# A change to a kernel

A Trainium2 kernel in Tile for eight cores. Each change is traced through the code before it is run; then its result is given, and at the end why.

## The inputs

From the reference program:

~~~python
kernel_name = 'mk_flamingo_gated_d1_seqx_r4_2a2c68'
~~~

The reference program's inputs, by name, type and shape, before any split over the cores:

~~~text
x: bfloat16 [4, 1024, 256]
ctx_1024: bfloat16 [4, 77, 256]
g_xattn: bfloat16 [1]
g_ffn: bfloat16 [1]
L0_xattn_W_q: bfloat16 [256, 256]
L0_xattn_b_q: bfloat16 [256]
L0_xattn_W_k: bfloat16 [256, 256]
L0_xattn_b_k: bfloat16 [256]
L0_xattn_W_v: bfloat16 [256, 256]
L0_xattn_b_v: bfloat16 [256]
L0_xattn_W_o: bfloat16 [256, 256]
L0_xattn_b_o: bfloat16 [256]
L0_ffn_ln_g: bfloat16 [256]
L0_ffn_ln_b: bfloat16 [256]
L0_ffn_Wr: bfloat16 [256, 7]
L0_ffn_W1: bfloat16 [7, 256, 1024]
L0_ffn_W3: bfloat16 [7, 256, 1024]
L0_ffn_W2: bfloat16 [7, 1024, 256]
L0_ffn_W1s: bfloat16 [256, 1024]
L0_ffn_W3s: bfloat16 [256, 1024]
L0_ffn_W2s: bfloat16 [1024, 256]
~~~

## The kernel

This version passes the check below.

~~~python
from concourse import mybir
from concourse.replica_groups import get_cc_xor_peer_info
import concourse.bass as bass
F32 = mybir.dt.float32
F16 = mybir.dt.float16
BF = mybir.dt.bfloat16
FR = mybir.dt.float32r
U32 = mybir.dt.uint32
AF = mybir.ActivationFunctionType
ALU = mybir.AluOpType
AX = mybir.AxisListType
B, S, D, T = 4, 1024, 256, 77
TP = 78
H, E, FF = 16, 7, 1024
CAPACITY = 732
EARLY = 5
EPS = 1e-5
GROUP = [list(range(8))]
NF = 2 * B * E
ET = mybir.EngineType
MANUAL = {ET.PE, ET.DVE, ET.Activation}
def input_shard_spec():
    return {}
def kernel(tc, ins, outs):
    nc = tc.nc
    out = outs[0]
    V, A, P, PE, SP = nc.vector, nc.scalar, nc.gpsimd, nc.tensor, nc.sync
    pid = nc.partition_id()
    with tc.sbuf_pool(name="const", bufs=1) as cp, tc.sbuf_pool(name="wts", bufs=1) as wp, tc.psum_pool(
        name="ps", bufs=1
    ) as ps:
        def bank(tag, dt=F32):
            return ps.tile([128, 512 if dt == F32 else 1024], dt, tag=tag, name="ps" + tag, bufs=2)
        def xbank(dt=F32):
            return bank("X", dt)
        ap_ctx = tc.sbuf_pool(name="attn", bufs=1)
        ap = ap_ctx.__enter__()
        order = tc.manual_schedule(engines=MANUAL | {ET.SP, ET.Pool})
        order.__enter__()
        xt = cp.tile([128, B, D], BF, name="xt")
        xv = ins["x"][:].rearrange("b (p c) d -> p b c d", c=8)
        ctx_sb = ap.tile([T, B, D], BF, name="ctx_sb")
        w_sb = {}
        for n in ("W_k", "W_q", "W_v", "W_o"):
            w_sb[n] = ap.tile([128, 2, D], BF, name=n)
        def load_w(n, q=SP):
            q.dma_start(out=w_sb[n][:], in_=ins["L0_xattn_" + n][:].rearrange("(k p) i -> p k i", p=128))
        brow = ap.tile([1, 2, H, 32], BF, name="brow")
        V.memset(brow[:, :, :, 16:32], 0.0)
        V.memset(brow[:, 0, :, 16:17], -4.0)
        rows = ap.tile([1, 4, D], BF, name="rows")
        gs = ap.tile([1, 2], BF, name="gs")
        idb = cp.tile([128, 128], BF, name="idb")
        P.memset(idb[:], 0.0)
        P.affine_select(out=idb[:], in_=idb[:], pattern=[[-1, 128]], base=0, channel_multiplier=1,
                        compare_op=ALU.not_equal, fill=1.0)
        A.preload_act_table_set("exp_and_others")
        A.dma_start(out=ctx_sb[:], in_=ins["ctx_1024"][:].rearrange("b t d -> t b d"))
        load_w("W_k", A)
        for b in (0, 2):
            SP.dma_start(out=xt[:, b : b + 2].unsqueeze(2), in_=xv[:, b : b + 2, bass.ds(pid, 1), :])
        load_w("W_q")
        SP.dma_start(out=brow[:, 0, :, 0:16], in_=ins["L0_xattn_b_k"][:].rearrange("(o h d) -> o h d", o=1, d=16))
        SP.dma_start(out=brow[:, 1, :, 0:16], in_=ins["L0_xattn_b_q"][:].rearrange("(o h d) -> o h d", o=1, d=16))
        load_w("W_v")
        load_w("W_o")
        SP.dma_start(out=rows[:, 2, :], in_=ins["L0_ffn_ln_g"][:].unsqueeze(0))
        SP.dma_start(out=rows[:, 3, :], in_=ins["L0_ffn_ln_b"][:].unsqueeze(0))
        SP.dma_start(out=rows[:, 0, :], in_=ins["L0_xattn_b_v"][:].unsqueeze(0))
        SP.dma_start(out=gs[:, 0:1], in_=ins["g_xattn"][:].unsqueeze(0))
        SP.dma_start(out=gs[:, 1:2], in_=ins["g_ffn"][:].unsqueeze(0))
        SP.dma_start(out=rows[:, 1, :], in_=ins["L0_xattn_b_o"][:].unsqueeze(0))
        wr_sb = ap.tile([128, 2, E], BF, name="wr_sb")
        SP.dma_start(out=wr_sb[:], in_=ins["L0_ffn_Wr"].rearrange("(k p) e -> p k e", p=128))
        w1s = wp.tile([128, 2, FF], BF, name="w1s")
        w3s = wp.tile([128, 2, FF], BF, name="w3s")
        w2s = wp.tile([128, 8, D], BF, name="w2s")
        SP.dma_start(out=w1s[:], in_=ins["L0_ffn_W1s"].rearrange("(k p) f -> p k f", p=128))
        SP.dma_start(out=w3s[:], in_=ins["L0_ffn_W3s"].rearrange("(k p) f -> p k f", p=128))
        SP.dma_start(out=w2s[:], in_=ins["L0_ffn_W2s"].rearrange("(k p) d -> p k d", p=128))
        w1, w3, w2 = [], [], []
        def load_expert(e, pool):
            t = pool[:, e - EARLY] if e >= EARLY else pool.tile([128, 6, FF], BF, name=f"we_{e}")
            t1, t3, t2 = t[:, 0:2], t[:, 2:4], t[:, 4:6].rearrange("p k (c d) -> p (k c) d", d=D)
            SP.dma_start(out=t1, in_=ins["L0_ffn_W1"][e].rearrange("(k p) f -> p k f", p=128))
            SP.dma_start(out=t3, in_=ins["L0_ffn_W3"][e].rearrange("(k p) f -> p k f", p=128))
            SP.dma_start(out=t2, in_=ins["L0_ffn_W2"][e].rearrange("(k p) d -> p k d", p=128))
            w1.append(t1)
            w3.append(t3)
            w2.append(t2)
        for e in range(EARLY):
            load_expert(e, wp)
        hm = ap.tile([128, 4], F32, name="hm")
        P.memset(hm[:], 0.25)
        P.affine_select(out=hm[:], in_=hm[:], pattern=[[-32, 4]], base=0, channel_multiplier=1, compare_op=ALU.is_ge, fill=0.0)
        P.affine_select(out=hm[:], in_=hm[:], pattern=[[32, 4]], base=31, channel_multiplier=-1, compare_op=ALU.is_ge, fill=0.0)
        hmb = hm[:].unsqueeze(2).to_broadcast([128, 4, TP])
        mhalf = cp.tile([128, 2], F32, name="mhalf")
        P.memset(mhalf[:], -0.5)
        ones = cp.tile([128, 128], BF, name="ones")
        V.memset(ones[:], 1.0)
        wkT = ap.tile([128, 2, H, 32], BF, name="wkT")
        V.memset(wkT[:, :, :, 16:32], 0.0)
        wqT = ap.tile([128, 2, H, 32], FR, name="wqT")
        V.memset(wqT[:, :, :, 16:32].bitcast(F32), 0.0)
        ctxT = ap.tile([128, 2, B, TP], BF, name="ctxT")
        V.memset(ctxT[:, :, :, T:TP], 0.0)
        mps = [ap.tile([128, H, 32], F16, name=f"mp{i}") for i in range(2)]
        for m in mps:
            V.memset(m[:], 0.0)
        zrow = cp.tile([1, 512], BF, name="zrow")
        V.memset(zrow[:], 0.0)
        idf = cp.tile([128, 128], F32, name="idf")
        idh = cp.tile([128, 128], F16, name="idh")
        V.tensor_copy(idf[:], idb[:])
        V.tensor_copy(idh[:], idb[:])
        every = [cp.tile([128, 8, D], BF, name=f"every{b}") for b in range(B)]
        vh = ap.tile([T, B, H, 17], F16, name="vh")
        P.memset(vh[:, :, :, 16:17], 1.0)
        P.memset(every[0][:].bitcast(F32), 0.0)
        def transpose_w(n, p):
            for k in range(2):
                for o in range(2):
                    PE.transpose(p[:, k * 256 + o * 128 : k * 256 + o * 128 + 128],
                                 w_sb[n][:, o, k * 128 : k * 128 + 128], idb[:])
        def keep_warm(n, at=None):
            p = live[at] if at else bank("B")
            for _ in range(n):
                PE.matmul(p[:, 256:384], ones[:], ones[:], start=True, stop=True)
        live = {}
        keep_warm(17)
        cps = xbank(BF)
        cpv = cps[:, 0 : 2 * B * TP].rearrange("p (k b t) -> p k b t", k=2, b=B)
        for k in range(2):
            for b in range(B):
                PE.transpose(cpv[:, k, b, 0:T], ctx_sb[:, b, k * 128 : k * 128 + 128], idb[0:T, 0:T])
        for k in range(2):
            A.activation(ctxT[:, k, :, 0:T], cpv[:, k, :, 0:T], AF.Copy)
        p = xbank(BF)
        transpose_w("W_k", p)
        A.activation(wkT[:].rearrange("p k h d -> p (k h) d")[:, :, 0:16],
                     p[:, 0:512].rearrange("p (h d) -> p h d", d=16), AF.Copy)
        one = ones[0:1, 0:1]
        cv = cp.tile([128, 16], F32, name="cv")
        gz = cp.tile([128, 2], F32, name="gz")
        tg = cp.tile([128, 2], F32, name="tg")
        def biases():
            cvp = live["biases"] = bank("Y")
            for i in range(2):
                for c in range(4):
                    PE.matmul(cvp[:, 4 * i + c : 4 * i + c + 1], brow[:, i, 4 * c : 4 * c + 4, :].rearrange("o h d -> o (h d)"),
                              one, start=True, stop=True)
            A.activation(cv[:, 0:8], cvp[:, 0:8], AF.Copy)
        def queries_w():
            p = xbank(BF)
            keep_warm(5)
            transpose_w("W_q", p)
            A.activation(wqT[:].rearrange("p k h d -> p (k h) d")[:, :, 0:16],
                         p[:, 0:512].rearrange("p (h d) -> p h d", d=16), AF.Copy)
        KA = ap.tile([128, 4, B, TP], F32, name="KA")
        KAb = [ap.tile([128, 4, 4, TP], FR, name=f"KAb{b}", tag="KAb", bufs=3) for b in range(3)]
        kps = {}
        def key_mm(c):
            kp = kps[c] = bank("AB"[c % 2])
            for k in range(2):
                PE.matmul(kp[:, 0 : B * TP], wkT[:, k, 4 * c : 4 * c + 4, :].rearrange("p h d -> p (h d)"),
                          ctxT[:, k].rearrange("p b t -> p (b t)"), start=(k == 0), stop=(k == 1))
        def key_act(c):
            A.activation(KA[:, c].rearrange("p b t -> p (b t)"), kps[c][:, 0 : B * TP], AF.Identity, bias=cv[:, c : c + 1])
        def key_dve(c):
            V.scalar_tensor_tensor(KAb[0][:, c], kps[c][:, 0:TP].unsqueeze(1).to_broadcast([128, 4, TP]), cv[:, c : c + 1], hmb,
                                   op0=ALU.add, op1=ALU.mult)
        wvT = ap.tile([128, 2, D], BF, name="wvT")
        woT = ap.tile([128, 2, D], FR, name="woT")
        def values_w():
            p = xbank(BF)
            transpose_w("W_v", p)
            A.activation(wvT[:].rearrange("p k d -> p (k d)"), p[:, 0:512], AF.Copy)
        st = ap.tile([128, B, 6], F32, name="st")
        mv = ap.tile([128, B, 2], F32, name="mv")
        rstd = ap.tile([128, B], F32, name="rstd")
        xn = ap.tile([128, B, D], F32, name="xn")
        xnT = ap.tile([128, 2, 512], FR, name="xnT")
        QA = ap.tile([128, 4, 512], FR, name="QA")
        def stats(hf):
            for b in (2 * hf, 2 * hf + 1):
                V.bn_stats(st[:, b], xt[:, b])
        def spread(hf):
            for b in (2 * hf, 2 * hf + 1):
                V.bn_aggr(mv[:, b], st[:, b])
            bs = slice(2 * hf, 2 * hf + 2)
            V.tensor_scalar(rstd[:, bs], mv[:, bs, 1], EPS, None, op0=ALU.add)
            P.tensor_tensor(rstd[:, bs], rstd[:, bs], mhalf[:], op=ALU.pow)
        def normed(*bs):
            for b in bs:
                V.tensor_scalar(xn[:, b], xt[:, b], mv[:, b, 0:1], rstd[:, b : b + 1], op0=ALU.subtract, op1=ALU.mult)
        def normedT(hf):
            hs = slice(256 * hf, 256 * hf + 256)
            two = [xbank(), xbank()]
            for b in (2 * hf, 2 * hf + 1):
                for k in range(2):
                    PE.transpose(two[k][:, (b % 2) * 128 : (b % 2) * 128 + 128], xn[:, b, k * 128 : k * 128 + 128], idf[:])
            A.activation(xnT[:, 0, hs], two[0][:, 0:256], AF.Copy)
            V.tensor_copy(xnT[:, 1, hs], two[1][:, 0:256])
        def queries_mm(hf):
            hs = slice(256 * hf, 256 * hf + 256)
            for c2 in range(2):
                qp = live["q", hf, c2] = xbank()
                for c in (2 * c2, 2 * c2 + 1):
                    for k in range(2):
                        PE.matmul(qp[:, (c % 2) * 256 : (c % 2) * 256 + 256],
                                  wqT[:, k, 4 * c : 4 * c + 4, :].rearrange("p h d -> p (h d)"), xnT[:, k, hs],
                                  start=(k == 0), stop=(k == 1))
        def queries_out(hf):
            hs = slice(256 * hf, 256 * hf + 256)
            for c in range(4):
                src = live["q", hf, c // 2][:, (c % 2) * 256 : (c % 2) * 256 + 256]
                if hf and c < 2:
                    V.tensor_scalar(QA[:, c, hs], src, cv[:, 4 + c : 5 + c], None, op0=ALU.add)
                else:
                    A.activation(QA[:, c, hs], src, AF.Identity, bias=cv[:, 4 + c : 5 + c])
        def columns():
            p = live["columns"] = bank("Y")
            for i, r in enumerate((2, 3, 0)):
                for k in range(2):
                    PE.matmul(p[:, 2 * i + k : 2 * i + k + 1], rows[:, r, 128 * k : 128 * k + 128], one, start=True, stop=True)
            PE.matmul(p[:, 6:8], ones[0:1, :], gs[:], start=True, stop=True)
            A.activation(cv[:, 8:16], p[:, 0:8], AF.Copy)
            A.activation(gz[:], p[:, 0:2], AF.Copy, scale=(1.0 + EPS) ** -0.5)
            A.activation(tg[:], cv[:, 14:16], AF.Tanh)
        def values(b2):
            vp = xbank() if b2 else bank("Y")
            for b in (2 * b2, 2 * b2 + 1):
                for k in range(2):
                    PE.matmul(vp[0:T, (b % 2) * 256 : (b % 2) * 256 + 256], ctxT[:, k, b, 0:T], wvT[:, k],
                              start=(k == 0), stop=(k == 1))
            vv = vp[0:T, :].rearrange("p (b h d) -> p (b h) d", b=2, d=16)
            vhv = vh[:, 2 * b2 : 2 * b2 + 2].rearrange("p b h d -> p (b h) d")[:, :, 0:16]
            A.activation(vhv, vv, AF.Copy)
        bvB = ap.tile([128, 2, 128], FR, name="bvB")
        xb = wqT[:].rearrange("p k h d -> p (k h d)").bitcast(F32).rearrange("p (b d) -> p b d", b=B)
        bias_sb = ap.tile([128, D], F32, name="bias_sb")
        def prep_wo():
            p = xbank(BF)
            transpose_w("W_o", p)
            A.activation(woT[:].rearrange("p k d -> p (k d)"), p[:, 0:512], AF.Copy)
        def prep_o():
            p = live["bo"] = xbank()
            for k in range(2):
                PE.matmul(p[:, 0:D], bvB[:, k], woT[:, k], start=(k == 0), stop=False)
            PE.matmul(p[:, 0:D], ones[0:1, :], rows[:, 1, :], start=False, stop=True)
        def prep_x():
            A.activation(bias_sb[:], live["bo"][:, 0:D], AF.Copy, scale=tg[:, 0:1])
            for b in range(B):
                P.tensor_tensor(xb[:, b], xt[:, b], bias_sb[:], op=ALU.add)
        gwr = ap.tile([128, 2, 8], F32, name="gwr")
        g12 = ap.tile([128, 2, 16], FR, name="g12")
        bB = ap.tile([128, 2, 128], BF, name="bB")
        br8 = ap.tile([128, 8], F32, name="br8")
        iota = cp.tile([128, 128], BF, name="iota")
        slot1 = cp.tile([128, 1], F32, name="slot1")
        iota7 = cp.tile([128, E], F32, name="iota7")
        tri = cp.tile([128, 128], BF, name="tri")
        ramp = cp.tile([128, 16], BF, name="ramp")
        below = cp.tile([128, 8], BF, name="below")
        tb = cp.tile([128, 8, 128], BF, name="tb")
        def prep_pool():
            P.tensor_copy(bvB[:], cv[:, 12:14].unsqueeze(2).to_broadcast([128, 2, 128]))
            P.memset(gwr[:], 0.0)
            P.iota(iota7[:], pattern=[[1, E]], base=0, channel_multiplier=0, allow_small_or_imprecise_dtypes=True)
            for k in range(2):
                P.tensor_scalar(gwr[:, k, 0:E], wr_sb[:, k], gz[:, k : k + 1], None, op0=ALU.mult)
            P.tensor_copy(g12[:, :, 0:8], gwr[:])
            P.tensor_tensor(g12[:, :, 8:16], gwr[:], g12[:, :, 0:8].bitcast(F32), op=ALU.subtract)
            P.tensor_copy(bB[:], cv[:, 10:12].unsqueeze(2).to_broadcast([128, 2, 128]))
        def prep_router():
            p = xbank()
            for k in range(2):
                PE.matmul(p[:, 0:E], bB[:, k], wr_sb[:, k], start=(k == 0), stop=(k == 1))
            V.memset(br8[:, E:8], -1e30)
            V.tensor_copy(br8[:, 0:E], p[:, 0:E])
        def prep_positions():
            P.iota(slot1[:], pattern=[[0, 1]], base=1, channel_multiplier=1, allow_small_or_imprecise_dtypes=True)
            P.memset(tri[:], 1.0)
            P.affine_select(out=tri[:], in_=tri[:], pattern=[[1, 128]], base=0, channel_multiplier=-1,
                            compare_op=ALU.is_gt, fill=0.0)
            P.iota(iota[:], pattern=[[1, 128]], base=1, channel_multiplier=0, allow_small_or_imprecise_dtypes=True)
            P.memset(ramp[:, 0:8], 1.0)
            P.memset(ramp[:, 8:16], 0.0)
            P.tensor_copy(below[:], ramp[:, bass.ds(8 - pid, 8)])
        def prep_blocks(c0, c1):
            P.tensor_tensor(tb[:, c0:c1], idb[:].unsqueeze(1).to_broadcast([128, c1 - c0, 128]),
                            below[:, c0:c1].unsqueeze(2).to_broadcast([128, c1 - c0, 128]), op=ALU.mult)
        X1 = cp.tile([128, B, D], F32, name="X1")
        st2 = ap.tile([128, B, 6], F32, name="st2")
        mv2 = ap.tile([128, B, 2], F32, name="mv2")
        rstd2 = ap.tile([128, B], F32, name="rstd2")
        nmr = ap.tile([128, B], F32, name="nmr")
        zb = cp.tile([128, B, D], BF, name="zb")
        hT = cp.tile([128, 2, 512], BF, name="hT")
        lg = ap.tile([128, B, 8], F32, name="lg")
        top = cp.tile([128, B, 8], F32, name="top")
        tix = ap.tile([128, B, 8], U32, name="tix")
        oh = cp.tile([128, 2, B, E], BF, name="oh")
        def s1_mm(b, c, tag="A"):
            p = live["s1", b, c] = bank(tag)
            PE.matmul(p[:, 0 : 4 * TP], QA[:, c, 128 * b : 128 * b + 128], KAb[b][:, c].rearrange("p i t -> p (i t)"),
                      start=True, stop=True)
        def s1_max(b, c):
            with nc.allow_low_precision(reason="the max is rounded to float16"):
                V.tensor_reduce(mps[b % 2][:, 4 * c : 4 * c + 4, 16],
                                live["s1", b, c][:, 0 : 4 * TP].rearrange("p (i t) -> p i t", t=TP)[:, :, 0:T],
                                axis=AX.X, op=ALU.max)
        def s1(b, r):
            for c in (2 * r, 2 * r + 1):
                s1_mm(b, c)
                s1_max(b, c)
        def mt(b, r):
            if r == 0:
                live["mt", b] = bank("Y", F16)
                live["q2", b] = ap.tile([128, 4, 128], FR, name="q2", tag="q2", bufs=2)
                live["PT", b] = ap.tile([T, 4, 4, 128], F16, name="PT", tag="PT", bufs=2)
            p, q2 = live["mt", b], live["q2", b]
            for c in (2 * r, 2 * r + 1):
                PE.transpose(p[:, 128 * c : 128 * c + 128], mps[b % 2][:, 4 * c : 4 * c + 4, :].rearrange("p h d -> p (h d)"), idh[:])
            cs = slice(2 * r, 2 * r + 2)
            V.tensor_tensor(q2[:, cs], p[:, 256 * r : 256 * r + 256].rearrange("p (c t) -> p c t", c=2),
                            QA[:, cs, 128 * b : 128 * b + 128].bitcast(F32), op=ALU.add)
        def s2(b, r):
            q2, PT = live["q2", b], live["PT", b]
            for c in (2 * r, 2 * r + 1):
                p = bank("B")
                for i in range(4):
                    PE.matmul(p[0:T, 128 * i : 128 * i + 128], KAb[b][:, c, i, 0:T], q2[:, c, :], start=True, stop=True)
                A.activation(PT[:, c].rearrange("p i t -> p (i t)"), p[0:T], AF.Exp)
        def pv(b, r):
            PT = live["PT", b]
            if r == 0:
                live["pv", b] = bank("Y")
            for h in range(8 * r, 8 * r + 8):
                PE.matmul(live["pv", b][:, 17 * h : 17 * h + 17], PT[:, h // 4, h % 4, :], vh[:, b, h, :], start=True, stop=True)
        def norm1(b):
            n = live["pv", b][:, 0 : 16 * 17].rearrange("p (h d) -> p h d", d=17)
            live["rec", b] = rec = ap.tile([128, H], F32, name="rec", tag="rec", bufs=2)
            V.reciprocal(rec[:], n[:, :, 16])
        def norm2(b):
            n = live["pv", b][:, 0 : 16 * 17].rearrange("p (h d) -> p h d", d=17)
            live["at", b] = at = ap.tile([128, H, 16], F32, name="at", tag="at", bufs=2)
            V.tensor_tensor(at[:], n[:, :, 0:16], live["rec", b][:].unsqueeze(2).to_broadcast([128, H, 16]), op=ALU.mult)
        def norm(b):
            norm1(b)
            norm2(b)
        def trans(b, on_act=True):
            at = live["at", b]
            p = bank("Y") if b == 3 else xbank()
            for k in range(2):
                PE.transpose(p[:, 128 * k : 128 * k + 128], at[:, 8 * k : 8 * k + 8].rearrange("p h d -> p (h d)"), idf[:])
            aT = ap.tile([128, 2, 128], FR, name="aT", tag="aT", bufs=2)
            aTf = aT[:].rearrange("p k t -> p (k t)")
            if on_act:
                A.activation(aTf, p[:, 0:256], AF.Copy)
            else:
                V.tensor_copy(aTf, p[:, 0:256])
            live["aT", b] = aT
        def proj_mm(b):
            aT = live["aT", b]
            p = live["proj", b] = xbank() if b == 0 else bank("A" if b == 1 else "Y")
            for k in range(2):
                PE.matmul(p[:, 0:D], aT[:, k], woT[:, k], start=(k == 0), stop=(k == 1))
        def x1(b):
            V.scalar_tensor_tensor(X1[:, b], live["proj", b][:, 0:D], tg[:, 0:1], xb[:, b], op0=ALU.mult, op1=ALU.add)
        def bn(b):
            V.bn_stats(st2[:, b], X1[:, b])
        def aggr(b):
            V.bn_aggr(mv2[:, b], st2[:, b])
        def power(b, n=1):
            V.tensor_scalar(rstd2[:, b : b + n], mv2[:, b : b + n, 1], EPS * EPS / (1.0 + EPS), None, op0=ALU.add)
            P.tensor_tensor(rstd2[:, b : b + n], rstd2[:, b : b + n], mhalf[:, 0:n], op=ALU.pow)
        def proj_out(b):
            x1(b)
            bn(b)
            aggr(b)
            power(b)
        def zed(b):
            z = xn[:, b]
            V.tensor_scalar(z, X1[:, b], mv2[:, b, 0:1], rstd2[:, b : b + 1], op0=ALU.subtract, op1=ALU.mult)
            live["z", b] = z
        def copied(b):
            A.activation(zb[:, b], live["z", b], AF.Copy)
        def zedT(b, on_act=True):
            z = live["z", b]
            p = xbank()
            for k in range(2):
                PE.transpose(p[:, 128 * k : 128 * k + 128], z[:, 128 * k : 128 * k + 128], idf[:])
            z1 = xnT[:, :, 128 * b : 128 * b + 128]
            pk = p[:, 0:256].rearrange("p (k t) -> p k t", k=2)
            if on_act:
                A.activation(z1, pk, AF.Copy)
            else:
                V.tensor_copy(z1, pk)
            live["zp", b] = p, z1
        def rest(b):
            p, z1 = live["zp", b]
            z2 = ap.tile([128, 2, 128], FR, name="z2", tag="z2", bufs=3)
            V.tensor_tensor(z2[:], p[:, 0:256].rearrange("p (k t) -> p k t", k=2), z1.bitcast(F32), op=ALU.subtract)
            live["zz", b] = z1, z2
        def hT_of(b, on_act=False, ks=(0, 1)):
            p, z1 = live["zp", b]
            for k in ks:
                if on_act:
                    A.activation(hT[:, k, 128 * b : 128 * b + 128], z1[:, k].bitcast(F32), AF.Identity, scale=gz[:, k : k + 1],
                                 bias=cv[:, 10 + k : 11 + k])
                    continue
                P.tensor_scalar(hT[:, k, 128 * b : 128 * b + 128], z1[:, k].bitcast(F32), gz[:, k : k + 1], cv[:, 10 + k : 11 + k],
                                op0=ALU.mult, op1=ALU.add)
        def route(b, n=0):
            z1, z2 = live["zz", b]
            lgp = bank("Y")
            for k in range(2):
                PE.matmul(lgp[:, 0:16], z1[:, k], g12[:, k], start=(k == 0), stop=False, skip_group_check=True)
                fill(n)
            for k in range(2):
                PE.matmul(lgp[:, 0:8], z2[:, k], g12[:, k, 0:8], start=False, stop=(k == 1), skip_group_check=True)
                if k == 0:
                    fill(n)
            live["lgp", b] = lgp
        def lg1(b):
            V.tensor_tensor(lg[:, b], live["lgp", b][:, 0:8], br8[:], op=ALU.add)
        def lg2(b):
            V.tensor_tensor(lg[:, b], live["lgp", b][:, 8:16], lg[:, b], op=ALU.add)
        def topk(*bs):
            for b in bs:
                V.max(top[:, b], lg[:, b])
            for b in bs:
                V.max_index(tix[:, b], top[:, b], lg[:, b])
            for b in bs:
                V.tensor_tensor(oh[:, :, b, :], tix[:, b, 0:2].unsqueeze(2).to_broadcast([128, 2, E]),
                                iota7[:].unsqueeze(1).to_broadcast([128, 2, E]), op=ALU.is_equal)
        stats(0)
        spread(0)
        P.memset(every[1][:].bitcast(F32), 0.0)
        def keys(b):
            if b == 3:
                KAb.append(ap.tile([128, 4, 4, TP], FR, name="KAb3", tag="KAb", bufs=3))
            for c in range(4):
                P.tensor_tensor(KAb[b][:, c], KA[:, c, b].unsqueeze(1).to_broadcast([128, 4, TP]), hmb, op=ALU.mult)
        us = cp.tile([128, 8, 512], BF, name="us")
        late = []
        def products(n, eng=None):
            for _ in range(n):
                dst, a, b = late.pop(0)
                (eng or P).tensor_tensor(dst, a, b, op=ALU.mult)
        todo = [(b, j, part, i, k) for b in range(B) for j in range(2) for part in range(2) for i in range(4) for k in range(2)]
        def fill(n):
            for _ in range(n):
                b, j, part, i, k = todo.pop(0)
                if part == i == k == 0:
                    tag = "AB"[j]
                    live["sh", b, j] = bank(tag), bank(tag)
                p, w, f = live["sh", b, j][part], (w1s, w3s)[part], 4 * j + i
                PE.matmul(p[:, 128 * i : 128 * i + 128], w[:, k, f * 128 : f * 128 + 128],
                          hT[:, k, 128 * b : 128 * b + 128], start=(k == 0), stop=(k == 1))
        def fill_to(b, j):
            while todo and todo[0][:2] <= (b, j):
                fill(1)
        def sh_act(b, j, on_pool=False):
            fill_to(b, j)
            pa, pb = live["sh", b, j]
            sg = cp.tile([128, 512], BF, name="sg", tag="sg", bufs=4)
            A.activation(sg[:], pa[:], AF.Silu)
            dst, sgv = us[:, 4 * j : 4 * j + 4, 128 * b : 128 * b + 128], sg[:].rearrange("p (f t) -> p f t", f=4)
            if on_pool:
                sv = cp.tile([128, 512], BF, name="sv", tag="sv", bufs=4)
                A.activation(sv[:], pb[:], AF.Copy)
                late.append((dst, sgv, sv[:].rearrange("p (f t) -> p f t", f=4)))
            else:
                V.tensor_tensor(dst, sgv, pb[:].rearrange("p (f t) -> p f t", f=4), op=ALU.mult)
        def sh_down(b):
            live["shd", b] = acc = bank("Y")[:, 0:D]
            for f in range(8):
                PE.matmul(acc, us[:, f, b * 128 : b * 128 + 128], w2s[:, f], start=(f == 0), stop=(f == 7))
        def sh_add(b):
            V.scalar_tensor_tensor(X1[:, b], live["shd", b], tg[:, 1:2], X1[:, b], op0=ALU.mult, op1=ALU.add)
        queries_w()
        for c in range(2):
            key_mm(c)
        biases()
        key_act(0)
        stats(1)
        normed(0, 1)
        spread(1)
        normedT(0)
        key_act(1)
        key_dve(0)
        key_mm(2)
        key_mm(3)
        key_act(2)
        key_act(3)
        keys(1)
        keys(2)
        for c in (1, 2, 3):
            key_dve(c)
        queries_mm(0)
        keep_warm(8, "biases")
        queries_out(0)
        s1_mm(0, 0)
        s1_mm(0, 1)
        keep_warm(3, "biases")
        s1_mm(0, 2, "B")
        keep_warm(3, "biases")
        s1_mm(0, 3, "B")
        for c in range(3):
            s1_max(0, c)
        values_w()
        mt(0, 0)
        s1_mm(1, 0)
        s1_mm(1, 1)
        s1_max(0, 3)
        s2(0, 0)
        s1_max(1, 0)
        mt(0, 1)
        columns()
        prep_wo()
        s1_max(1, 1)
        normed(2)
        normed(3)
        prep_pool()
        for t in every[2:4]:
            P.memset(t[:].bitcast(F32), 0.0)
        prep_positions()
        values(0)
        s2(0, 1)
        mt(1, 0)
        normedT(1)
        s1(1, 1)
        queries_mm(1)
        s2(1, 0)
        queries_out(1)
        mt(1, 1)
        keys(3)
        s1(2, 0)
        prep_o()
        s2(1, 1)
        mt(2, 0)
        s1(2, 1)
        pv(0, 0)
        pv(0, 1)
        norm(0)
        prep_x()
        s2(2, 0)
        mt(2, 1)
        s1(3, 0)
        trans(0)
        s2(2, 1)
        mt(3, 0)
        s1(3, 1)
        proj_mm(0)
        pv(1, 0)
        pv(1, 1)
        s2(3, 0)
        x1(0)
        norm1(1)
        mt(3, 1)
        values(1)
        bn(0)
        norm2(1)
        aggr(0)
        power(0)
        prep_blocks(0, 5)
        s2(3, 1)
        A.preload_act_table_set("silu_and_others")
        trans(1, False)
        pv(2, 0)
        pv(2, 1)
        norm1(2)
        proj_mm(1)
        zed(0)
        norm2(2)
        pv(3, 0)
        x1(1)
        zedT(0)
        pv(3, 1)
        trans(2)
        keep_warm(8)
        hT_of(0, True, (1,))
        hT_of(0, False, (0,))
        bn(1)
        norm1(3)
        aggr(1)
        power(1)
        norm2(3)
        proj_mm(2)
        prep_blocks(5, 8)
        rest(0)
        fill(6)
        trans(3)
        x1(2)
        zed(1)
        fill(6)
        zedT(1)
        bn(2)
        proj_mm(3)
        fill(4)
        sh_act(0, 0, True)
        aggr(2)
        power(2)
        hT_of(1)
        x1(3)
        bn(3)
        prep_router()
        route(0, 2)
        zed(2)
        aggr(3)
        rest(1)
        power(3)
        fill(10)
        sh_act(0, 1, True)
        zedT(2, False)
        hT_of(2)
        fill(6)
        route(1, 2)
        zed(3)
        rest(2)
        for b in (0, 1):
            lg1(b)
        for b in (0, 1):
            lg2(b)
        fill(4)
        sh_act(1, 0, True)
        fill(4)
        zedT(3, False)
        hT_of(3)
        fill(6)
        route(2, 2)
        rest(3)
        sh_act(1, 1, True)
        fill(4)
        route(3, 2)
        topk(0, 1)
        products(1)
        fill_to(2, 0)
        for b in (2, 3):
            lg1(b)
        for b in (2, 3):
            lg2(b)
        topk(2, 3)
        gate = cp.tile([128, 2, B], F32, name="gate")
        gd = cp.tile([128, B], F32, name="gd")
        V.tensor_tensor(gd[:], top[:, :, 0], top[:, :, 1], op=ALU.subtract)
        products(1, V)
        sh_act(2, 0)
        A.activation(gd[:], gd[:], AF.Tanh, scale=0.5)
        V.tensor_scalar(gate[:, 0], gd[:], 0.5, 0.5, op0=ALU.mult, op1=ALU.add)
        V.tensor_scalar(gate[:, 1], gd[:], -0.5, 0.5, op0=ALU.mult, op1=ALU.add)
        fill_to(2, 1)
        for b in range(B):
            copied(b)
        oa = cp.tile([128, 8, NF], BF, name="oa")
        ohf = oh[:].rearrange("p k b e -> p (k b e)")
        with tc.collective(replica_groups=GROUP, shared_outs=[oa[:]], sems=1) as cc:
            (recv,) = cc.sems
            cc.remote_dma_broadcast_einops(oa[:], ohf, remote_sem=recv, repeat="R p f -> S p R f")
            cc.wait_inc(recv, 16, acquire=[oa[:]])
        ap_ctx.__exit__(None, None, None)
        fp_ctx = tc.sbuf_pool(name="ffn", bufs=1, reuse_waits="tile")
        fp = fp_ctx.__enter__()
        order.__exit__(None, None, None)
        cnt = fp.tile([128, NF], BF, name="cnt")
        def counts():
            with nc.allow_low_precision(reason="small integers"):
                V.tensor_reduce(cnt[:], oa[:].rearrange("p c f -> p f c"), axis=AX.X, op=ALU.add)
        kp2 = fp.tile([128, 2, B, E], BF, name="kp2")
        kk = fp.tile([128, B, E], BF, name="kk")
        kkf = kk[:].rearrange("p b e -> p (b e)")
        loc = fp.tile([128, B, E], F32, name="loc")
        def ranks_mm():
            live["pp"] = pp = xbank()
            for c in range(8):
                PE.matmul(pp[:, 0:NF], tb[:, c], oa[:, c], start=(c == 0), stop=False, skip_group_check=True)
        def ranks_mm2():
            pp = live["pp"]
            PE.matmul(pp[:, 0:NF], tri[:], cnt[:], start=False, stop=False, skip_group_check=True)
            for s in range(1, 8):
                PE.matmul(pp[:, E * s : NF], ones[:], cnt[:, 0 : NF - E * s], start=False, stop=(s == 7), skip_group_check=True)
        def kept():
            V.scalar_tensor_tensor(kp2[:].rearrange("p k b e -> p (k b e)"), live["pp"][:, 0:NF], float(CAPACITY), ohf,
                                   op0=ALU.is_lt, op1=ALU.mult)
            V.tensor_tensor(kk[:], kp2[:, 0], kp2[:, 1], op=ALU.add)
        def local_mm():
            live["lp"] = lp = xbank()
            PE.matmul(lp[:, 0 : B * E], tri[:], kkf, start=True, stop=False, skip_group_check=True)
            for s in range(1, 4):
                PE.matmul(lp[:, E * s : B * E], ones[:], kkf[:, 0 : (B - s) * E], start=False, stop=(s == 3), skip_group_check=True)
        def local():
            V.scalar_tensor_tensor(loc[:].rearrange("p b e -> p (b e)"), live["lp"][:, 0 : B * E], 1.0, kkf,
                                   op0=ALU.add, op1=ALU.mult)
        lgs = fp.tile([128, E, 2, B], BF, name="lgs")
        lgT = fp.tile([2 * B * E, 128], BF, name="lgT")
        lgD = tc.dram_tile([2 * B * E, 128], BF, name="lgD")
        lgB = fp.tile([128, E, 2, 512], BF, name="lgB")
        def slot_gates():
            gk2 = fp.tile([128, 2, B, E], F32, name="gk2")
            P.tensor_copy(lgs[:, :, 0, :], loc[:].rearrange("p b e -> p e b"))
            P.tensor_tensor(gk2[:], kp2[:], gate[:].unsqueeze(3).to_broadcast([128, 2, B, E]), op=ALU.mult)
            P.tensor_tensor(lgs[:, :, 1, :], gk2[:, 0].rearrange("p b e -> p e b"), gk2[:, 1].rearrange("p b e -> p e b"), op=ALU.add)
        def slots_mm():
            p = xbank(BF)
            PE.transpose(p[0 : 2 * B * E, 0:128], lgs[:].rearrange("p e g b -> p (e g b)"), idb[:])
            A.activation(lgT[:], p[0 : 2 * B * E, 0:128], AF.Copy)
            SP.dma_start(out=lgD, in_=lgT[:])
            for e0, e1 in ((0, 3), (3, 7)):
                SP.dma_start(out=lgB[:, e0:e1].rearrange("p e g t -> p (e g t)"),
                             in_=lgD[e0 * 2 * B : e1 * 2 * B, :].rearrange("r t -> (r t)").partition_broadcast(128))
        def back(e):
            V.scalar_tensor_tensor(dT[:, e], lgB[:, e, 0], slot1[:], lgB[:, e, 1], op0=ALU.is_equal, op1=ALU.mult)
        def silu_mul(dst, pa, pb):
            sg = fp.tile([128, 512], BF, name="sg", tag="sg", bufs=3)
            A.activation(sg[:], pa, AF.Silu)
            V.tensor_tensor(dst, sg[:], pb, op=ALU.mult)
        dm = fp.tile([128, B, E, 128], BF, name="dm")
        dT = fp.tile([128, E, 512], BF, name="dT")
        he = fp.tile([128, 2, E, 128], BF, name="he")
        def onehots(e):
            V.tensor_tensor(dm[:, :, e, :], iota[:].unsqueeze(1).to_broadcast([128, B, 128]),
                            loc[:, :, e].unsqueeze(2).to_broadcast([128, B, 128]), op=ALU.is_equal)
        def dispatch(e0, n):
            p = xbank()
            for k in range(2):
                for b in range(B):
                    PE.matmul(p[:, 256 * k : 256 * k + n * 128], zb[:, b, k * 128 : k * 128 + 128],
                              dm[:, b, e0 : e0 + n, :].rearrange("p e c -> p (e c)"), start=(b == 0), stop=(b == B - 1))
            for k in range(2):
                dst, src = he[:, k, e0 : e0 + n, :].rearrange("p e c -> p (e c)"), p[:, 256 * k : 256 * k + n * 128]
                if e0 == 0 and k == 0:
                    V.tensor_scalar(dst, src, gz[:, k : k + 1], cv[:, 10 + k : 11 + k], op0=ALU.mult, op1=ALU.add)
                else:
                    A.activation(dst, src, AF.Identity, scale=gz[:, k : k + 1], bias=cv[:, 10 + k : 11 + k])
        def up(e, half):
            if half == 0:
                live["ue", e] = fp.tile([128, 8, 128], BF, name="ue", tag="ue", bufs=2)
            ue = live["ue", e]
            pa, pb = bank("A"), bank("B")
            for w, p in ((w1[e], pa), (w3[e], pb)):
                for i in range(4):
                    f = 4 * half + i
                    for k in range(2):
                        PE.matmul(p[:, i * 128 : i * 128 + 128], w[:, k, f * 128 : f * 128 + 128], he[:, k, e, :],
                                  start=(k == 0), stop=(k == 1))
            silu_mul(ue[:, 4 * half : 4 * half + 4, :].rearrange("p f c -> p (f c)"), pa[:], pb[:])
        def down(e):
            ue = live["ue", e]
            yp = xbank()
            for f in range(8):
                PE.matmul(yp[:, 0:D], ue[:, f], w2[e][:, f], start=(f == 0), stop=(f == 7))
            ye = fp.tile([128, D], BF, name=f"ye{e}")
            A.activation(ye[:], yp[:, 0:D], AF.Copy)
            live["ye", e] = ye
        def shared_part(b, f0, f1):
            if f0 == 0:
                live["acc", b] = bank("A")[:, 0:D]
            for f in range(f0, f1):
                PE.matmul(live["acc", b], us[:, f, b * 128 : b * 128 + 128], w2s[:, f], start=(f == 0), stop=False)
        def combine(b):
            acc = live["acc", b] if b == 2 else bank("Y")[:, 0:D]
            if b == 3:
                for f in range(8):
                    PE.matmul(acc, us[:, f, b * 128 : b * 128 + 128], w2s[:, f], start=(f == 0), stop=False)
            if b == 2:
                shared_part(2, 3, 8)
            for e in range(E):
                if b == 0 and e == E - 1:
                    shared_part(2, 0, 3)
                PE.matmul(acc, dT[:, e, b * 128 : b * 128 + 128], live["ye", e][:], start=(b < 2 and e == 0), stop=(e == E - 1))
            V.scalar_tensor_tensor(fin[b][:], acc, tg[:, 1:2], X1[:, b], op0=ALU.mult, op1=ALU.add)
        most = fp.tile([1, 1], mybir.dt.int32, name="most")
        def most_taken():
            p = xbank()
            for b in range(B):
                PE.matmul(p[0:1, 0:E], ones[:, 0:1], kk[:, b], start=(b == 0), stop=(b == B - 1))
            V.tensor_reduce(most[:], p[0:1, 0:E], axis=AX.X, op=ALU.max)
        def extra_pass(q):
            locq = fp.tile([128, B, E], F32, name=f"locq{q}")
            gkf = fp.tile([128, E, B], F32, name=f"gkf{q}")
            V.tensor_scalar(locq[:], loc[:], -128.0 * q, None, op0=ALU.add)
            V.tensor_copy(gkf[:], lgs[:, :, 1, :])
            for e in range(E):
                for b in range(B):
                    V.tensor_scalar(dm[:, b, e, :], iota[:], locq[:, b, e : e + 1], None, op0=ALU.is_equal)
                dispatch(e, 1)
                for half in range(2):
                    up(e, half)
                yq = fp.tile([128, D], BF, name="yq", tag="yq", bufs=2)
                yp = xbank()
                for f in range(8):
                    PE.matmul(yp[:, 0:D], live["ue", e][:, f], w2[e][:, f], start=(f == 0), stop=(f == 7))
                A.activation(yq[:], yp[:, 0:D], AF.Copy)
                for b in range(B):
                    V.tensor_scalar(dm[:, b, e, :], iota[:], locq[:, b, e : e + 1], gkf[:, e, b : b + 1],
                                    op0=ALU.is_equal, op1=ALU.mult)
                p = xbank(BF)
                for b in range(B):
                    PE.transpose(p[:, 128 * b : 128 * b + 128], dm[:, b, e, :], idb[:])
                dq = fp.tile([128, 512], BF, name="dq", tag="dq", bufs=2)
                V.tensor_copy(dq[:], p[:, 0:512])
                for b in range(B):
                    acc = bank("Y")[:, 0:D]
                    PE.matmul(acc, dq[:, 128 * b : 128 * b + 128], yq[:], start=True, stop=True)
                    V.scalar_tensor_tensor(X1[:, b], acc, tg[:, 1:2], X1[:, b], op0=ALU.mult, op1=ALU.add)
        fin = [fp.tile([128, D], BF, name=f"fin{b}") for b in range(B)]
        gather = tc.collective(replica_groups=GROUP, shared_outs=[t[:] for t in every], sems=B)
        cc = gather.__enter__()
        def send():
            for arm in tc.SwitchCoreId([ET.Pool, ET.SP]):
                rank = arm.logical % 8
                peer = get_cc_xor_peer_info(arm.logical, rank, node_id_4=arm.node_id_4)
                for b in range(B):
                    cc.remote_dma(every[b][:, rank, :], fin[b][:], remote_sem=cc.sems[b], pid=peer.peer_pid,
                                  routing_id=peer.peer_routing_id, dma_engine_mask=peer.peer_dma_mask)
                if rank == 0:
                    inc = sum(get_cc_xor_peer_info(arm.logical + r, r, node_id_4=arm.node_id_4).peer_dma_mask.bit_count()
                              for r in range(8))
                    for b in range(B):
                        cc.wait_inc(cc.sems[b], inc, acquire=[every[b][:]])
                        SP.dma_start(out=out[b].rearrange("(p c) d -> p c d", c=8), in_=every[b][:])
        with tc.manual_schedule(engines=MANUAL):
            counts()
            sh_down(0)
            ranks_mm()
            products(1, V)
            fill(6)
            ranks_mm2()
            kept()
            sh_act(2, 1, True)
            sh_act(3, 0, True)
            local_mm()
            products(1, V)
            local()
            onehots(0)
            sh_down(1)
            slot_gates()
            fill(2)
            dispatch(0, 1)
            onehots(1)
            onehots(2)
            fill_to(3, 1)
            slots_mm()
            sh_act(3, 1, True)
            products(3)
            wlate = fp.tile([128, E - EARLY, 6, FF], BF, name="wlate")
            P.tensor_copy(wlate[0:1, :, :, 0:1], lgB[0:1, E - 1, 1, 0 : 6 * (E - EARLY)].rearrange("p (e k) -> p e k", k=6).unsqueeze(3))
            for e in range(EARLY, E):
                load_expert(e, wlate)
            dispatch(1, 1)
            up(0, 0)
            dispatch(2, 1)
            up(0, 1)
            onehots(3)
            for e in range(1, E + 1):
                if e < E:
                    up(e, 0)
                    if e + 3 < E:
                        onehots(e + 3)
                    if e == 3:
                        most_taken()
                    if e % 2 == 0 and e + 1 < E:
                        dispatch(e + 1, min(2, E - e - 1))
                    up(e, 1)
                down(e - 1)
                if e in (2, 3):
                    sh_add(e - 2)
                if e >= 2:
                    back(e - 2)
        over = nc.values_load(most[0:1, 0:1], min_val=0, max_val=B * 128)
        def finish():
            cc.rebase()
            with tc.manual_schedule(engines=MANUAL):
                back(E - 1)
                for b in range(B):
                    combine(b)
            send()
        with tc.If(over <= 128, preferred_fallthrough_block=True) as within:
            finish()
        with within.Else():
            extra_pass(1)
            with tc.If(over > 256):
                extra_pass(2)
            with tc.If(over > 384):
                extra_pass(3)
            finish()
        gather.__exit__(None, None, None)
        fp_ctx.__exit__(None, None, None)
~~~

## The check

Each version is built for the chip and then run in the instruction-level simulator with its race detector on. The run must end, and the outputs must be finite and agree with the reference within bounds. A version can fail by a data race, a semaphore race, a deadlock, NaN or inf, wrong values, a read of memory that it has not written, or a refusal by the build. The simulator fills memory that was never written with NaN and refuses most reads of bytes that still belong to an earlier tile. Tile gives a tile its slot at its first write; tiles of one tag take their slots in the order in which the code first writes them, while other ready work may be reordered; a deadlock over slots is found when the kernel is built.

## Change 1, to the kernel above

~~~diff
--- before.py
+++ after.py
@@ -229,7 +229,7 @@
             A.activation(gz[:], p[:, 0:2], AF.Copy, scale=(1.0 + EPS) ** -0.5)
             A.activation(tg[:], cv[:, 14:16], AF.Tanh)
         def values(b2):
-            vp = xbank() if b2 else bank("Y")
+            vp = xbank()
             for b in (2 * b2, 2 * b2 + 1):
                 for k in range(2):
                     PE.matmul(vp[0:T, (b % 2) * 256 : (b % 2) * 256 + 256], ctxT[:, k, b, 0:T], wvT[:, k],
@@ -515,28 +515,28 @@
         mt(0, 0)
         s1_mm(1, 0)
         s1_mm(1, 1)
+        prep_wo()
         s1_max(0, 3)
         s2(0, 0)
         s1_max(1, 0)
         mt(0, 1)
-        columns()
-        prep_wo()
-        s1_max(1, 1)
         normed(2)
         normed(3)
+        s1_max(1, 1)
         prep_pool()
         for t in every[2:4]:
             P.memset(t[:].bitcast(F32), 0.0)
         prep_positions()
-        values(0)
+        normedT(1)
         s2(0, 1)
+        columns()
         mt(1, 0)
-        normedT(1)
         s1(1, 1)
         queries_mm(1)
         s2(1, 0)
         queries_out(1)
         mt(1, 1)
+        values(0)
         keys(3)
         s1(2, 0)
         prep_o()
~~~

### Trace

1. Hunks in order.
 - `values(b2)`: `vp` now always comes from PSUM tag X (bufs=2). For b2=0 it used tag Y.
 - `prep_wo()` moves up, to just after `s1_mm(1, 1)`: one X bank, writes `woT`.
 - `columns()` moves from before `normed(2)` to after `s2(0, 1)`: one Y bank, writes `cv[:, 8:16]`, `gz`, `tg`.
 - `s1_max(1, 1)` goes below `normed(2)` and `normed(3)`.
 - `normedT(1)` moves ahead of `s2(0, 1)`: two X banks.
 - `values(0)` moves after `mt(1, 1)`.
 - `prep_pool()` keeps its line, so it now precedes `columns()`.

2. X rotation. Does the added X user starve? The order is `values_w`, `prep_wo`, two for `normedT(1)`, two for `queries_mm(1)`, `values(0)`, `prep_o`. `normedT(1)` takes back the `values_w` and `prep_wo` slots, whose only readers are ACT copies written earlier. `queries_mm(1)` reuses the `normedT` banks after one ACT copy and one DVE copy, both earlier in order. `values(0)` reuses the q bank for c2=0, read by `queries_out(1)`, which is written before it. `prep_o` takes the other q bank. Each release depends only on earlier instructions, so no slot cycle appears.

3. Y rotation. The sequence is now biases, mt0, columns, mt1, mt2, pv0. columns takes the biases bank, whose last users are the `keep_warm(3, "biases")` matmuls and the `cv[:, 0:8]` copy. mt1 takes the mt0 bank after the add in `mt(0, 1)`. mt2 takes the columns bank after its copies; pv0 takes the mt1 bank after `mt(1, 1)`. All precede the reuse, so the alternation closes.

4. `prep_wo` early: `transpose_w("W_o", p)` reads `w_sb["W_o"]`, filled by `load_w("W_o")` near the top, and `woT` is first read in `prep_o`. `normedT(1)` reads `xn[:, 2]` and `xn[:, 3]`, written by `normed(2)` and `normed(3)` above it on DVE. `values(0)` reads `wvT` from `values_w` and precedes `pv(0, 0)`, which reads `vh`. These hold.

5. `columns()` late: who reads its outputs before the new position? `tg` is first read in `prep_x`, later. For `cv` and `gz`, `prep_pool()` runs `P.tensor_copy(bvB[:], cv[:, 12:14]...)`, then for k=0 and 1 `P.tensor_scalar(gwr[:, k, 0:E], wr_sb[:, k], gz[:, k : k + 1], ...)`, and last `P.tensor_copy(bB[:], cv[:, 10:12]...)`.

6. Writers of those bytes: `cv` is written by `A.activation(cv[:, 0:8], cvp[:, 0:8], AF.Copy)` in `biases()`, covering columns 0 to 7 only. Columns 8 to 15 come only from `A.activation(cv[:, 8:16], p[:, 0:8], AF.Copy)` in `columns()`. `gz` has one writer, `A.activation(gz[:], p[:, 0:2], ...)`, also there. `columns()` is called once, now below `prep_pool()`.

7. Could the scheduler restore the order? The outer `tc.manual_schedule(engines=MANUAL | {ET.SP, ET.Pool})` includes both Pool and ACT. Dependencies follow trace order, so the later ACT write becomes a write-after-read behind the Pool read. The Pool read cannot see the ACT value.

8. First trips: `bvB` copies `cv[:, 12:14]`, 2 never-written fp32 words per partition. The k=0 `tensor_scalar` then takes `gz[:, 0:1]` from a tile without any prior write, hence one that has no slot from a first write. k=1 takes `gz[:, 1:2]` likewise; `bB` takes `cv[:, 10:12]`. If execution went on, NaN fill would pass through `bvB` into `prep_o`, `bias_sb` and `xb`, and through `g12` and `bB` into the router.

9. `s1_max(1, 1)` after the two `normed` calls still precedes `mt(1, 0)`, which transposes `mps[1]` chunks 0 and 1. That move holds.

10. Weighing: the bank rotations close, so neither a slot deadlock nor a bank conflict is expected. The reads of `cv[:, 12:14]` and `gz` before their only writer are certain on every schedule. NaN further on would be the consequence; the earliest fault is the unwritten read itself. The forecast is a failure by reading never-written memory in `prep_pool()`.

Verdict before the run: it reads memory that it has not written, or goes out of bounds (chance of passing: 2 in 100).

### Result

The version read memory that it had not written, or went out of bounds.

~~~text
concourse.bass_interp.WorkerFailure: Worker process crashed during simulation: 1 (exit code 1), 2 (exit code 1), 3 (exit code 1), 4 (exit code 1), 5 (exit code 1), 6 (exit code 1), 7 (exit code 1), 8 (exit code 1)
Worker 1 raised RuntimeError: Attempt to read data for sbuf tensor cv_241 (id: 41) accessed memory that's uninitialized
(The other workers' errors are in this exception's `raised`, and on stderr.)
~~~

## Trying a fix

Step 8 names this fault: worker 1's tensor `cv_241` is `cv`, first read unwritten by `prep_pool()` at columns 12 and 13; the other workers' errors are not printed. A repair must trace `columns()` first; moving `prep_pool()` below it keeps the late `columns()`.

~~~diff
--- before.py
+++ after.py
@@ -524,5 +524,4 @@
         normed(3)
         s1_max(1, 1)
-        prep_pool()
         for t in every[2:4]:
             P.memset(t[:].bitcast(F32), 0.0)
@@ -531,4 +530,5 @@
         s2(0, 1)
         columns()
+        prep_pool()
         mt(1, 0)
         s1(1, 1)
~~~

`cv[:, 8:16]` and `gz` are now written before the Pool reads them. `bvB` is still written before `prep_o()`, and `g12`, `bB` and `iota7` before the router. `prep_positions()` needs none of these, so Pool may run it first. The new risk is a Pool wait on ACT ahead of `keys(3)`, but every such edge points forward. The X and Y rotations are unchanged and close, so a hidden second fault is unlikely. Chance of passing: 93 in 100.

The patched version was refused by the build.

~~~text
[INTERNAL_ERROR] [NCC_INLA001] Unhandled exception with message: === BIR verification failed ===
Reason: Instruction output is consumed by FP32r matmult I-355 but is not rounded to FP32r
Instruction: I-591
Opcode: TensorTensor
Instruction Source: (TensorTensor: I-591)Source Kernel "test_kernel:timed_kernel"File "kernel.py",line 255
~~~

### A second try, on top of the first

The unwritten read is no longer reported; the build now refuses a fault that the first one hid. By the diff's line numbers, line 255 is `P.tensor_tensor(xb[:, b], xt[:, b], bias_sb[:], op=ALU.add)` in `prep_x()`. `xb` is `wqT` bitcast to F32, and `wqT` feeds the FP32r matmuls of `queries_mm`, so I-355 is likely one of them. Both `queries_mm` calls precede `prep_x()` in code, so the verifier likely pairs writer and reader over shared bytes under the moved order; the message does not tell which moved line tipped it. A repair can keep unrounded F32 sums out of bytes an FP32r matmul reads. A new 4 KiB tile would cost space. `KA` is F32, holds 1248 words against 1024, feeds no matmul, and is last read by `keys(3)`, before `prep_x()`.

~~~diff
--- before.py
+++ after.py
@@ -239,5 +239,5 @@
             A.activation(vhv, vv, AF.Copy)
         bvB = ap.tile([128, 2, 128], FR, name="bvB")
-        xb = wqT[:].rearrange("p k h d -> p (k h d)").bitcast(F32).rearrange("p (b d) -> p b d", b=B)
+        xb = KA[:].rearrange("p c b t -> p (c b t)")[:, 0 : B * D].rearrange("p (b d) -> p b d", b=B)
         bias_sb = ap.tile([128, D], F32, name="bias_sb")
         def prep_wo():
~~~

No FP32r matmul reads `KA`, so the refused pairing has no bytes left to rest on. `keys(1)`, `keys(2)` and `keys(3)` all read `KA` before `prep_x()`, on the same Pool queue, and Tile tracks the overwrite. `x1(b)` reads `xb` afterwards, and no tile is added. The risks are a refusal of another FP32r operand, or a wrong reading of the verifier's pairing, since its reader I-355 is not printed with a line. Chance of passing: 84 in 100.

The patched version passed the check.

The pass confirms both patches together, each cure resting on its own move: `columns()` is traced before `prep_pool()`, and unrounded sums leave `wqT`. It does not confirm why I-355 was paired with `xb`; that reading was a guess. "a fault that the first one hid" is wrong by the printed check: the build comes first, and the failing version reached the simulator. The patched version was not run on a chip.

## Why change 1 failed

One rule decides the failure of change 1; a second came up only at the first patch. Dependencies follow the order in which the code issues accesses, so a write issued after a read can only follow it; memory gained through `biases()` does not make the other columns of `cv` written. In the kernel before change 1 `columns()` stood above `prep_pool()` and protected the reads.

The build adds a second rule: it refuses a compute instruction's output, a memset's such as that of `wqT` through an F32 view apart, that it takes as consumed by an FP32r matmul but not rounded to FP32r. `xb` put plain F32 sums into the bytes of `wqT`. The code issues both `queries_mm` calls before those sums, so no matmul takes them as values, and the kernel before change 1 passed with the same alias. Why the build paired them only after the first patch is not settled; that patch moved only `prep_pool()`, which points to the resulting instruction order. The view over `KA` removes the shared bytes. It meets the build's rule and changes no value that a matmul takes; the unwritten read is cured by the first patch alone.

A chip would be harmed by the first fault: the Pool copy would take whatever the bytes held into `bvB`, then `prep_o()` and the residual, and stale `gz` into the router weights (not run).

The trace in hindsight. Steps 5 to 8 decided it: the Pool reads in `prep_pool()`, the single writer in `columns()`, the trace-order argument. The message gives no columns; `cv[:, 12:14]` is the likely pair, because `bvB` comes first in the function.

The trace stops at that read and does not weigh the alias of `xb` on `wqT`, which the build refused once `prep_pool()` had moved.

The failing version reached the simulator, so the build bears out steps 2 and 3 that the bank rotations form no slot cycle. The patched version keeps every move of change 1 except the order of `prep_pool()` against `columns()`, and it passed. Steps 4 and 9, which the first run left open, hold there.

To carry over. When a call that fills part of a shared constant tile is moved down, list every reader of those columns, helpers on other engines included, and check that each is still issued after the writer; a tile partly filled earlier does not cover the remaining columns. When the cure moves a reader, check also the tiles that reuse an FP32r operand's bytes as plain F32: a tile that no FP32r matmul reads is the safer place.
